# Attention mask for the turned scores: part of the mask seeding of the PSUM score banks moved from TensorE to ScalarE

A Trainium2 kernel in raw Bass, reviewed for correctness before it was run.

## The reference

~~~python
import numpy as np
import jax
import jax.numpy as jnp
def _softmax(x, axis=-1):
    return jax.nn.softmax(x, axis=axis)
def _gelu(x):
    return jax.nn.gelu(x, approximate=True)
def _silu(x):
    return jax.nn.silu(x)
def _sigmoid(x):
    return jax.nn.sigmoid(x)
def _layernorm(x, axis=-1, eps=1e-05):
    m = jnp.mean(x, axis=axis, keepdims=True)
    v = jnp.var(x, axis=axis, keepdims=True)
    return (x - m) / jnp.sqrt(v + eps)
def _scatter_add(tgt, idx, src, axis=0):
    return tgt.at[idx].add(src)
def _segment_sum(src, seg, n):
    return jax.ops.segment_sum(src, seg, n)
kernel_name = 'mk_macaron_d1_jaxref_r8_05fe4f'
def setup_inputs(seed: int=0):
    np.random.seed(seed)
    _w = jnp.asarray
    def _L0_attn_setup():
        import jax, jax.numpy as jnp
        import numpy as np
        D_MODEL = 128
        N_HEADS = 8
        N_KV_HEADS = 4
        HEAD_DIM = D_MODEL // N_HEADS
        N_REP = N_HEADS // N_KV_HEADS
        WINDOW = 128
        SINKS = 4
        ROPE_BASE = 10000.0
        SCALE = 1.0 / np.sqrt(HEAD_DIM)
        def _trigram_dirs():
            t = np.array([[s0, s1, s2] for s0 in (1.0, -1.0) for s1 in (1.0, -1.0) for s2 in (1.0, -1.0)], dtype=np.float32)
            t = t / np.linalg.norm(t, axis=1, keepdims=True)
            return jnp.asarray(t[:N_HEADS])
        def _rope_tables(T):
            inv_freq = 1.0 / ROPE_BASE ** (jnp.arange(0, HEAD_DIM, 2, dtype=jnp.float32) / HEAD_DIM)
            freqs = jnp.arange(T, dtype=jnp.float32)[:, None] * inv_freq[None, :]
            return (jnp.cos(freqs), jnp.sin(freqs))
        def _apply_rope(t, cos, sin):
            t1, t2 = jnp.split(t, 2, axis=-1)
            c = cos[None, None, :, :]
            s = sin[None, None, :, :]
            return jnp.concatenate([t1 * c - t2 * s, t2 * c + t1 * s], axis=-1)
        key = jax.random.key(seed)
        ks = jax.random.split(key, 6)
        B, T = (2, 256)
        std = 0.02
        x = jax.random.normal(ks[0], (B, T, D_MODEL), jnp.float32)
        Wq = jax.random.normal(ks[1], (D_MODEL, N_HEADS * HEAD_DIM), jnp.float32) * std
        Wk = jax.random.normal(ks[2], (D_MODEL, N_KV_HEADS * HEAD_DIM), jnp.float32) * std
        Wv = jax.random.normal(ks[3], (D_MODEL, N_KV_HEADS * HEAD_DIM), jnp.float32) * std
        Wo = jax.random.normal(ks[4], (D_MODEL, D_MODEL), jnp.float32) * std
        head_scales = jax.random.normal(ks[5], (N_HEADS,), jnp.float32) * 0.1
        head_dirs = _trigram_dirs()
        return {'x': x, 'Wq': Wq, 'Wk': Wk, 'Wv': Wv, 'Wo': Wo, 'head_scales': head_scales, 'head_dirs': head_dirs}
    _L0_attn_in = _L0_attn_setup()
    def _L0_ffn_setup():
        import jax, jax.numpy as jnp
        import numpy as np
        import math
        D_MODEL = 128
        N_EXPERTS = 16
        D_FF = 512
        CAP_FACTOR = 1.25
        MIN_CAPACITY = 4
        def _capacity(num_tokens, num_experts):
            cap = math.floor(CAP_FACTOR * num_tokens / num_experts)
            cap += cap % 2
            return max(cap, MIN_CAPACITY)
        def _top1_router(gate_logits, capacity):
            s, e = gate_logits.shape
            probs = jax.nn.softmax(gate_logits, axis=-1)
            top1 = jnp.argmax(gate_logits, axis=-1)
            mask = jax.nn.one_hot(top1, e, dtype=jnp.int32)
            ranks = jnp.cumsum(mask, axis=0) - 1
            mask = mask * (ranks < capacity).astype(jnp.int32)
            rank1 = jnp.sum(mask * ranks, axis=-1)
            ranks_oh = jax.nn.one_hot(rank1, capacity, dtype=probs.dtype)
            weight = mask.astype(probs.dtype) * probs
            combine_weights = weight[:, :, None] * ranks_oh[:, None, :]
            sec_mask = combine_weights > 0
            return (combine_weights, sec_mask)
        key = jax.random.key(seed)
        k1, k2, k3, k4 = jax.random.split(key, 4)
        x = jax.random.normal(k1, (4, 256, D_MODEL), dtype=jnp.float32)
        gate_w = jax.random.normal(k2, (N_EXPERTS, D_MODEL), dtype=jnp.float32) * math.sqrt(0.1 / D_MODEL)
        w1 = jax.random.normal(k3, (N_EXPERTS, D_MODEL, D_FF), dtype=jnp.float32) * (1.0 / math.sqrt(D_MODEL))
        w2 = jax.random.normal(k4, (N_EXPERTS, D_FF, D_MODEL), dtype=jnp.float32) * (1.0 / math.sqrt(D_FF))
        return {'x': x, 'gate_w': gate_w, 'w1': w1, 'w2': w2}
    _L0_ffn_in = _L0_ffn_setup()
    _d = {'L0_attn_x': _L0_attn_in['x'], 'L0_attn_Wq': _L0_attn_in['Wq'], 'L0_attn_Wk': _L0_attn_in['Wk'], 'L0_attn_Wv': _L0_attn_in['Wv'], 'L0_attn_Wo': _L0_attn_in['Wo'], 'L0_attn_head_scales': _L0_attn_in['head_scales'], 'L0_attn_head_dirs': _L0_attn_in['head_dirs'], 'L0_ffn_gate_w': _L0_ffn_in['gate_w'], 'L0_ffn_w1': _L0_ffn_in['w1'], 'L0_ffn_w2': _L0_ffn_in['w2']}
    _x0 = _d['L0_attn_x']
    _d['L0_attn_x'] = jax.random.normal(jax.random.fold_in(jax.random.key(seed), 1), (8, 512, 128), dtype=_x0.dtype)
    del _x0
    return _d
def reference(L0_attn_x, L0_attn_Wq, L0_attn_Wk, L0_attn_Wv, L0_attn_Wo, L0_attn_head_scales, L0_attn_head_dirs, L0_ffn_gate_w, L0_ffn_w1, L0_ffn_w2):
    def _L0_attn_ref(x, Wq, Wk, Wv, Wo, head_scales, head_dirs):
        import jax, jax.numpy as jnp
        import numpy as np
        D_MODEL = 128
        N_HEADS = 8
        N_KV_HEADS = 4
        HEAD_DIM = D_MODEL // N_HEADS
        N_REP = N_HEADS // N_KV_HEADS
        WINDOW = 128
        SINKS = 4
        ROPE_BASE = 10000.0
        SCALE = 1.0 / np.sqrt(HEAD_DIM)
        def _trigram_dirs():
            t = np.array([[s0, s1, s2] for s0 in (1.0, -1.0) for s1 in (1.0, -1.0) for s2 in (1.0, -1.0)], dtype=np.float32)
            t = t / np.linalg.norm(t, axis=1, keepdims=True)
            return jnp.asarray(t[:N_HEADS])
        def _rope_tables(T):
            inv_freq = 1.0 / ROPE_BASE ** (jnp.arange(0, HEAD_DIM, 2, dtype=jnp.float32) / HEAD_DIM)
            freqs = jnp.arange(T, dtype=jnp.float32)[:, None] * inv_freq[None, :]
            return (jnp.cos(freqs), jnp.sin(freqs))
        def _apply_rope(t, cos, sin):
            t1, t2 = jnp.split(t, 2, axis=-1)
            c = cos[None, None, :, :]
            s = sin[None, None, :, :]
            return jnp.concatenate([t1 * c - t2 * s, t2 * c + t1 * s], axis=-1)
        B, T, C = x.shape
        q = (x @ Wq).reshape(B, T, N_HEADS, HEAD_DIM).transpose(0, 2, 1, 3)
        k = (x @ Wk).reshape(B, T, N_KV_HEADS, HEAD_DIM).transpose(0, 2, 1, 3)
        v = (x @ Wv).reshape(B, T, N_KV_HEADS, HEAD_DIM).transpose(0, 2, 1, 3)
        cos, sin = _rope_tables(T)
        q = _apply_rope(q, cos, sin)
        k = _apply_rope(k, cos, sin)
        k = jnp.repeat(k, N_REP, axis=1)
        v = jnp.repeat(v, N_REP, axis=1)
        scores = jnp.einsum('bhtd,bhsd->bhts', q, k) * SCALE
        qp = jnp.einsum('bhtd,hd->bht', q[..., :3], head_dirs)
        kp = jnp.einsum('bhsd,hd->bhs', k[..., :3], head_dirs)
        scores = scores + head_scales[None, :, None, None] * (qp[..., :, None] * kp[..., None, :])
        i = jnp.arange(T)[:, None]
        j = jnp.arange(T)[None, :]
        allowed = (j <= i) & ((j < SINKS) | (j >= i - WINDOW + 1))
        scores = jnp.where(allowed[None, None, :, :], scores, -jnp.inf)
        attn = jax.nn.softmax(scores, axis=-1)
        out = jnp.einsum('bhts,bhsd->bhtd', attn, v)
        out = out.transpose(0, 2, 1, 3).reshape(B, T, C)
        return out @ Wo
    def _L0_ffn_ref(x, gate_w, w1, w2):
        import jax, jax.numpy as jnp
        import numpy as np
        import math
        D_MODEL = 128
        N_EXPERTS = 16
        D_FF = 512
        CAP_FACTOR = 1.25
        MIN_CAPACITY = 4
        def _capacity(num_tokens, num_experts):
            cap = math.floor(CAP_FACTOR * num_tokens / num_experts)
            cap += cap % 2
            return max(cap, MIN_CAPACITY)
        def _top1_router(gate_logits, capacity):
            s, e = gate_logits.shape
            probs = jax.nn.softmax(gate_logits, axis=-1)
            top1 = jnp.argmax(gate_logits, axis=-1)
            mask = jax.nn.one_hot(top1, e, dtype=jnp.int32)
            ranks = jnp.cumsum(mask, axis=0) - 1
            mask = mask * (ranks < capacity).astype(jnp.int32)
            rank1 = jnp.sum(mask * ranks, axis=-1)
            ranks_oh = jax.nn.one_hot(rank1, capacity, dtype=probs.dtype)
            weight = mask.astype(probs.dtype) * probs
            combine_weights = weight[:, :, None] * ranks_oh[:, None, :]
            sec_mask = combine_weights > 0
            return (combine_weights, sec_mask)
        tokens = x.reshape(-1, D_MODEL)
        s = tokens.shape[0]
        capacity = _capacity(s, N_EXPERTS)
        gate_logits = tokens.astype(jnp.float32) @ gate_w.T
        combine_weights, sec_mask = _top1_router(gate_logits, capacity)
        dispatch = jnp.einsum('sec,sd->ecd', sec_mask.astype(tokens.dtype), tokens)
        h = jax.nn.gelu(jnp.einsum('ecd,edf->ecf', dispatch, w1))
        expert_out = jnp.einsum('ecf,efd->ecd', h, w2)
        out = jnp.einsum('sec,ecd->sd', combine_weights.astype(tokens.dtype), expert_out)
        return out.reshape(x.shape)
    x = L0_attn_x
    x = x + 0.5 * _L0_ffn_ref(_layernorm(x, axis=-1), L0_ffn_gate_w, L0_ffn_w1, L0_ffn_w2)
    x = x + _L0_attn_ref(_layernorm(x, axis=-1), L0_attn_Wq, L0_attn_Wk, L0_attn_Wv, L0_attn_Wo, L0_attn_head_scales, L0_attn_head_dirs)
    x = x + 0.5 * _L0_ffn_ref(_layernorm(x, axis=-1), L0_ffn_gate_w, L0_ffn_w1, L0_ffn_w2)
    return x
_drawn_inputs = setup_inputs
def setup_inputs(seed=0):
    import zlib
    import numpy as np
    out = dict(_drawn_inputs(seed))
    spreads = {}
    factors = {'L0_attn_Wq': 8.0,
     'L0_attn_Wk': 8.0,
     'L0_attn_Wv': 8.0,
     'L0_attn_Wo': 8.0,
     'L0_attn_head_scales': 8.0,
     'L0_attn_head_dirs': 8.0}
    for name, (base, spread) in spreads.items():
        noise = np.random.default_rng([zlib.crc32(name.encode()), seed]).standard_normal(out[name].shape)
        drawn = base * np.exp(spread * noise) if base else spread * noise
        out[name] = jnp.asarray(drawn.astype(out[name].dtype))
    for name, factor in factors.items():
        out[name] = (out[name] * factor).astype(out[name].dtype)
    return out
~~~

## The kernel before

This version passed the check below.

Parts that the change does not touch are left out, as marked.

~~~python
from contextlib import ExitStack
import numpy as np
import concourse.bass as bass
from concourse import mybir
F32 = mybir.dt.float32
BF16 = mybir.dt.bfloat16
I32 = mybir.dt.int32
ALU = mybir.AluOpType
ACT = mybir.ActivationFunctionType
X = mybir.AxisListType.X
P = 128
B, T, D = 8, 512, 128
TOKENS = B * T
TILES = TOKENS // P
TB = T // P
H, KV, HD = 8, 4, 16
G = H // KV
SINKS = 4
E, FF = 16, 512
CAP = 320
PAIRS = E // 2
HALF = P // 2
PC = 2 * CAP // P
FC = FF // P
ROW = D + 4
MEAN, RSTD, WEIGHT, TOKEN = D, D + 1, D + 2, D + 3
NOWHERE = 8000.0
EPS = 1e-5
SCALE = 0.25
MASKED = -1e30
PAYS = 4
RG = P // KV
HEADS = H + KV
SINK_FROM = 2
ST = TB - SINK_FROM
def constants():
# ... lines 37 to 67 left out
    addh("window", np.concatenate([prev, own], 1))
    addh("turned_window", np.concatenate([prev.T, own.T], 1))
    prev_sinks = np.where(p[None, :] < SINKS, 0.0, prev)
    addh("window1", np.concatenate([prev_sinks, own], 1))
    addh("turned_window1", np.concatenate([prev_sinks.T, own.T], 1))
    addh("upto", p[:, None] <= p[None, :])
    addh("ones", np.ones((P, P)))
# ... lines 75 to 82 left out
    bf16 = mybir.dt.np(BF16)
    return np.concatenate(list(tabs.values()), 1), at, np.concatenate(list(tabs16.values()), 1).astype(bf16), ath
class Count:
    def __init__(self, sem):
# ... lines 87 to 92 left out
    def value(self):
        at = self.base + self.local
        return at if self.turn is None else self.turn * self.per + at
    def up(self):
        self.local += 1
        return self.value()
class Bank:
    def __init__(self):
        self.last = None
    def take(self, eng, i, sem, reads, wait=lambda eng, s, value: eng.wait_ge(s, value)):
        if self.last is not None:
            s, value, at = self.last
            v = value(at if isinstance(at, int) == isinstance(i, int) else i - 1)
            if not isinstance(v, int) or v > 0:
                wait(eng, s, v)
        self.last = (sem, reads, i)
    def drain(self, eng, i):
        s, value, at = self.last
        eng.wait_ge(s, value(at if isinstance(at, int) else i - 1))
def macaron(nc, x, Wq, Wk, Wv, Wo, head_scales, head_dirs, gate_w, w1, w2, out):
    cf, at, ch, ath = constants()
    cf_d = nc.inline_tensor(cf, "tables")
    ch_d = nc.inline_tensor(ch, "tables16")
    cf_d, ch_d = (a.ap() if hasattr(a, "ap") and callable(a.ap) else a for a in (cf_d, ch_d))
    slots_d = [nc.dram_tensor(f"slots{i}", (E * CAP, ROW), F32, kind="Internal").ap() for i in range(2)]
    x1_d = nc.dram_tensor("x1", (TOKENS, D), F32, kind="Internal").ap()
# ... lines 119 to 126 left out
    with ctx:
        def sb(name, shape, dt=F32):
            return ctx.enter_context(nc.sbuf_tensor(name, shape, dt))
        def sem(name):
            return ctx.enter_context(nc.semaphore(name))
        cft = sb("cft", [P, cf.shape[1]])
        cht = sb("cht", [P, ch.shape[1]], BF16)
        tab = {k: cft[:, a:b] for k, (a, b) in at.items()}
        tab16 = {k: cht[:, a:b] for k, (a, b) in ath.items()}
        ident, identb = tab["ident"], tab16["identb"]
        cos4 = tab["cos"].rearrange("p (t d) -> p t d", t=TB)
        sin4 = tab["sin"].rearrange("p (t d) -> p t d", t=TB)
# ... lines 139 to 211 left out
        sc = [ctx.enter_context(nc.psum_tensor(f"sc{i}", [P, 2, 512], F32)) for i in range(2)]
        b4, b5, b6, b7 = (ctx.enter_context(nc.psum_tensor(f"b{i}", [P, 512], F32)) for i in (4, 5, 6, 7))
        hid = [sc[0][:, 0, 0:CAP], sc[0][:, 1, 0:CAP], sc[1][:, 0, 0:CAP], sc[1][:, 1, 0:CAP]]
        yps = [b6[:, 0:CAP], b7[:, 0:CAP]]
        b7r, b7s, b7v = b7[:, D:2 * D], b7[:, 2 * D:2 * D + H * SINKS], b7[:, 3 * D:4 * D]
# ... lines 217 to 243 left out
        r_based = sem("r_based")
        r_slots = sem("r_slots")
        r_payx = sem("r_payx")
        scattered = [sem(f"scattered{i}") for i in range(PAYS)]
        e_xn = sem("e_xn")
        e_turned = sem("e_turned")
        e_xT = sem("e_xT")
        e_hid = sem("e_hid")
        e_gelu = sem("e_gelu")
        e_yps = [sem("e_yps0"), sem("e_yps1")]
        e_yT = [sem("e_yT0"), sem("e_yT1")]
        e_back = sem("e_back")
        e_rows = sem("e_rows")
        e_scattered = [sem("e_scattered0"), sem("e_scattered1")]
        a_var = sem("a_var")
        a_rstd = sem("a_rstd")
        a_shift = sem("a_shift")
        a_xn = sem("a_xn")
        a_turned = sem("a_turned")
        a_xnT = sem("a_xnT")
        a_qkv = sem("a_qkv")
        a_qkv_copied = sem("a_qkv_copied")
        a_roped = sem("a_roped")
        a_bent = sem("a_bent")
        a_ksink = sem("a_ksink")
        a_vs = sem("a_vs")
        a_vsink = sem("a_vsink")
        qk_turned = sem("qk_turned")
        qk_copied = sem("qk_copied")
        v_copied = sem("v_copied")
        s_ready = sem("s_ready")
        s_maxed = sem("s_maxed")
        sink_ready = sem("sink_ready")
        nm_ready = sem("nm_ready")
        qn_turned = sem("qn_turned")
        qn_copied = sem("qn_copied")
        sinks_cleared = sem("sinks_cleared")
        ps_ready = sem("ps_ready")
        ps_exp = sem("ps_exp")
        st_ready = sem("st_ready")
        st_exp = sem("st_exp")
        pv_ready = sem("pv_ready")
        u_copied = sem("u_copied")
        u_turned = sem("u_turned")
        o_normed = sem("o_normed")
        o_turned = sem("o_turned")
        o_copied = sem("o_copied")
        wo_ready = sem("wo_ready")
        x_added = sem("x_added")
        N_WEIGHTS = 8
        def wait(eng, s, value):
            if not isinstance(value, int) or value > 0:
                eng.wait_ge(s, value)
        def wait_apart(eng, s, value):
            if isinstance(value, int):
                return wait(eng, s, value)
            value = eng.to_reg(value)
            eng.wait_ge(tables_in, 48)
            eng.wait_ge(s, value)
        def has(i, n):
            return not isinstance(i, int) or 0 <= i < n
        def sweep(eng, step, start, lo, hi, stop, counts=()):
            for i in range(start, lo):
# ... lines 307 to 313 left out
            for i in range(hi, stop):
                step(i)
        def sweep2(eng, step, start, lo, hi, stop, counts=()):
            for i in range(start, lo):
                step(i, i // 2, i % 2)
            with eng.Fori(lo // 2, hi // 2) as j:
                for c, per in counts:
                    c.enter(j - lo // 2, per)
                for u in range(2):
                    step(j * 2 + u, j, u)
            for c, per in counts:
                c.leave((hi - lo) // 2)
            for i in range(hi, stop):
                step(i, i // 2, i % 2)
        E_LO, E_HI = 1, PAIRS - 1
        E2_LO, E2_HI = 2, PAIRS - 2
        HALVES = (range(0, TB // 2), range(TB // 2, TB))
        LAST = 2 * B - 1
        def scattered_of(b):
            return scattered[b % PAYS], 16 * TB * ((B + b) // PAYS)
        def tiles(n, k):
            return xall[:, bass.ds(n, k), :]
        def rotate(v, link, u, bb):
            half, h = HD // 2, HEADS
            two = slice(2 * u, 2 * u + 2)
            v.memset(qk[bb % 3][:, two, 0:H, HD:HD + 1], 0.0)
            v.tensor_tensor(roped[:, two], qkv[:, two], cos4[:, two].unsqueeze(2).to_broadcast([P, 2, h, HD]), ALU.mult)
            v.tensor_tensor(rtmp[:, two, :, 0:half], qkv[:, two, :, half:], sin4[:, two, 0:half].unsqueeze(2).to_broadcast([P, 2, h, half]), ALU.mult)
            link(v.tensor_tensor(rtmp[:, two, :, half:], qkv[:, two, :, 0:half], sin4[:, two, half:].unsqueeze(2).to_broadcast([P, 2, h, half]), ALU.mult))
            v.tensor_tensor(qk[bb % 3][:, two, :, 0:HD], roped[:, two], rtmp[:, two], ALU.add).then_inc(a_roped, 1)
        def sink_tile(b, t):
            return b * ST + t - SINK_FROM
        block = ctx.enter_context(nc.Block())
        @block.sync
        def _(sp):
            def load(b):
                wait(sp, x_in[b % 2], 16 * (b // 2))
                sp.dma_start(xall[:, TB * b:TB * (b + 1), :], x_b[b]).then_inc(x_in[b % 2], 16)
            load(0)
            sp.dma_start(cft[:, :], cf_d).then_inc(tables_in, 16)
            sp.dma_start(gw[:, :], gate_w).then_inc(tables_in, 16)
            sp.dma_start(cht[:, :], ch_d).then_inc(tables_in, 16)
            load(1)
            load(2)
            sp.wait_ge(fresh_made, 2)
            for a in range(PAIRS):
                sp.dma_start(slots_p[0][a], fresh[:]).then_inc(fresh_out[0], 16)
            for b in range(3, B):
                load(b)
            for i in range(2):
                sp.dma_start(w1s[i][:, :], w1[i]).then_inc(w1_in[i], 16)
                sp.dma_start(w2s[i][:], w2_e[i]).then_inc(w2_in[i], 16)
            for g in range(G):
                sp.dma_start(wqkv[:, KV * HD * g:KV * HD * (g + 1)].rearrange("p (j d) -> p j d", d=HD),
                             Wq.rearrange("p (j g d) -> p g j d", g=G, d=HD)[:, g]).then_inc(weights_in, 16)
            sp.dma_start(wqkv[:, D:D + KV * HD], Wk).then_inc(weights_in, 16)
            sp.dma_start(wqkv[:, D + KV * HD:2 * D], Wv).then_inc(weights_in, 16)
            sp.dma_start(wo[:, :], Wo).then_inc(weights_in, 16)
            for g in range(G):
                sp.dma_start(dirs[:, KV * g:KV * (g + 1), :],
                             head_dirs.rearrange("(j g) c -> g j c", g=G)[g].unsqueeze(0).to_broadcast([P, KV, 3])).then_inc(weights_in, 16)
            sp.dma_start(hs[:, :], head_scales.unsqueeze(0).to_broadcast([P, H])).then_inc(weights_in, 16)
            sp.dma_start(x1_d, x_rows).then_inc(x_copied, 16)
            def experts(phase):
# ... lines 378 to 382 left out
                def step(p):
# ... lines 384 to 391 left out
                    if last_pair and phase == 1:
                        return
                    nxt = 0 if last_pair else p * 2 + 2
                    sp.wait_ge(e_hid, (g * 2 + 1) * FC)
                    sp.dma_start(w1s[0][:, :], w1[bass.ds(nxt, 1)].rearrange("e p f -> (e p) f")).then_inc(w1_in[0], 16)
# ... lines 397 to 420 left out
        def _(pe):
            mm, turn = nc.tensor.matmul, nc.tensor.transpose
            bank4, bank5, bank6, bank7 = Bank(), Bank(), Bank(), Bank()
            def warm(n, into=sc[1][:, 1, :]):
                for _ in range(n):
                    mm(into, identb, cht[:, 0:512], start=True, stop=True)
# ... lines 427 to 443 left out
            def r_ranks(g, i, g_of, bank, ps, ts=range(TB)):
                n = len(ts)
                pe.wait_ge(r_onehot, g + 1)
                if bank is not None:
                    bank.take(pe, i, r_based, lambda i: g_of(i) + 1)
                mm(ps[:, 0:n * E], tab16["upto"], onehot[:, ts[0]:ts[0] + n].rearrange("p t e -> p (t e)"), start=True, stop=False, skip_group_check=True)
                for t in range(n):
                    last = mm(ps[:, E * (t + 1):E * (n + 1)].rearrange("p (t e) -> p t e", e=E), tab16["ones"],
                              onehot[:, ts[0] + t:ts[0] + t + 1, :].to_broadcast([P, n - t, E]), start=False, stop=(t == n - 1), skip_group_check=True)
                last.then_inc(r_rank, 1)
            def route_step(k):
# ... lines 455 to 462 left out
            def experts(phase):
                g0 = PAIRS * phase
                def turn_in(p):
                    g = p + g0
                    wait(pe, e_rows, (max(g - 2, g0) if isinstance(p, int) else g - 2) * PC)
                    for c in range(PC):
                        pe.wait_ge(e_xn, g * PC + (c + 1))
                        last = turn(b4[:, P * c:P * (c + 1)] if c < 4 else b5[:, 0:P], en[:, c, :], ident)
                    last.then_inc(e_turned, 1)
                def up(p, a):
# ... lines 473 to 488 left out
                def turn_back(p):
# ... lines 490 to 492 left out
                    if has(p + 2, PAIRS):
                        pe.wait_ge(e_xT, g + 3)
                    else:
                        pe.wait_ge(e_rows, g * PC)
                    for c in range(PC):
                        last = turn(b4[:, P * c:P * (c + 1)] if c < 4 else b5[:, 0:P], yT[:, c, :], ident)
                    last.then_inc(e_back, 1)
                def step(p):
# ... lines 501 to 528 left out
            pe.wait_ge(weights_in, 16 * N_WEIGHTS)
            pe.wait_ge(weights_scaled, 1)
            pe.wait_ge(x1_in, 16)
            warm(8)
            def a_turn(bb, b):
                bank6.take(pe, b, a_xnT, lambda b: b + 4)
                for t in range(TB):
                    pe.wait_ge(a_xn, bb * TB + (t + 1))
                    last = turn(b6[:, P * t:P * (t + 1)], an[:, t, :], ident)
                last.then_inc(a_turned, 1)
            def a_project(bb, b, half):
                pe.wait_ge(a_xnT, bb + 1)
                bank6.take(pe, b, a_qkv_copied, lambda b: (b + 2) * 2 + half + 1)
                for u in range(2):
                    last = mm(b6[:, 2 * D * u:2 * D * (u + 1)], anT[:, 2 * half + u, :], wqkv[:, :],
                              start=(u == 0), stop=(u == 1), skip_group_check=True)
                last.then_inc(a_qkv, 1)
            def turn_qk(n, t, bb, b, d):
                pe.wait_ge(a_bent, bb + 1)
                bank4.take(pe, b, qk_copied, lambda b: b * TB + d + 1)
                for i in range(3):
                    last = turn(b4[:, P * i:P * (i + 1)], qk[bb % 3][:, t, KV * i:KV * (i + 1), :].rearrange("p h c -> p (h c)"), ident)
                last.then_inc(qk_turned, 1)
            def turn_qn(n, t, b):
                pe.wait_ge(nm_ready, n + 1)
                bank6.take(pe, b, qn_copied, lambda b: b * TB + t + 1)
                for g in range(G):
                    last = turn(b6[:, P * g:P * (g + 1)], qk[b % 3][:, t, KV * g:KV * (g + 1), :].rearrange("p h c -> p (h c)"), ident)
                last.then_inc(qn_turned, 1)
            def masks(n, t, h, maxed):
                wait(pe, s_maxed, maxed)
                lo = 0 if t else 1
                table = tab16["turned_window1" if t == 1 else "turned_window"].rearrange("p (b q) -> p b q", b=2)
                for jj in range(2):
                    bank = sc[h][:, jj, :].rearrange("p (b g q) -> p b g q", b=2, g=G)
                    mm(bank[:, lo:], identb, table[:, lo:].unsqueeze(2).to_broadcast([P, 2 - lo, G, P]),
                       start=True, stop=False, skip_group_check=True)
            def score(t, j, g):
                lo = 0 if t else P
                rows_j = slice(RG * j, RG * (j + 1))
                bank = sc[j // 2][:, j % 2, :].rearrange("p (g k) -> p g k", g=G)
                return mm(bank[:, g, lo:2 * P], qkT[rows_j, t, P * g:P * (g + 1)],
                          qkT[rows_j, t - 1:t + 1, G * P:] if t else qkT[rows_j, t, G * P:],
                          start=(g == 0), stop=(g == G - 1), skip_group_check=True)
            def turned_score(t, j, kb):
                rows_j = slice(RG * j, RG * (j + 1))
                bank = sc[j // 2][:, j % 2, :].rearrange("p (b g q) -> p b g q", b=2, g=G)
                return mm(bank[:, kb], qkT[rows_j, t - 1 + kb, G * P:], qnT[t % 2][rows_j], start=False, stop=(kb == 1), skip_group_check=True)
            def both_scores(c, tc, k, t, h):
                fresh_half, old_half = has(c, TILES), has(k, TILES)
                if old_half:
                    pe.wait_ge(qn_copied, k + 1)
                    masks(k, t, 1 - h, c * 2 + h if fresh_half else c * 2)
                if fresh_half:
                    pe.wait_ge(qk_copied, c + 1)
                    if c == 1:
                        pe.wait_ge(s_maxed, 1 + h)
                    wait(pe, st_exp, c * 2 - 3 + h)
                for i in range(2):
                    for jj in range(2):
                        if fresh_half:
                            last_s = score(tc, 2 * h + jj, i)
                            if i and jj:
                                last_s.then_inc(s_ready, 1)
                    for jj in range(2):
                        if old_half and (i or t):
                            last_t = turned_score(t, 2 * (1 - h) + jj, i)
                            if i and jj:
                                last_t.then_inc(st_ready, 1)
            def sink_scores(t, b, free):
# ... lines 599 to 613 left out
            def values(n, t):
# ... lines 615 to 617 left out
                pe.wait_ge(st_exp, n * 2 + 2)
                first = 0 if t else 1
                for kb in range(first, 2):
                    for j in range(KV):
# ... lines 622 to 635 left out
            def turn_out(n, b, d, t=0):
                pe.wait_ge(o_normed, n + 1)
                if t >= SINK_FROM:
                    pe.wait_ge(o_copied, n)
                else:
                    bank4.take(pe, b, o_copied, lambda b: b * TB + d + 1)
                turn(b4[:, 3 * P:4 * P], on[:, :], ident).then_inc(o_turned, 1)
# ... lines 643 to 646 left out
            def step(b):
                for t in range(TB):
# ... lines 649 to 685 left out
                    if t == 2 and has(b + 3, B):
                        a_turn(b + 3, b)
                        if b < -1:
                            warm(2 if b == -3 else 5)
                    if t == 3 and has(b - 1, B):
                        r_turn(b - 1 + B, b, lambda i: i - 1 + B, bank6, b6, (b - 1 + B) * TB)
            def closing():
                full, late = LAST - 1, (LAST, LAST + 1)
                turned, logits, ranks = sc[1][:, 0, :], sc[0][:, 0, :], sc[0][:, 1, :]
                bank_t, bank_l, bank_r = Bank(), Bank(), Bank()
                both_scores(TILES, 0, TILES - 1, TB - 1, 0)
# ... lines 697 to 731 left out
        def _(act):
            act.wait_ge(gw_turned, 1)
            nc.scalar.copy(gwT[:, :], b6[:, 0:E]).then_inc(gw_copied, 1)
            def normalise(n0, dst, r, nb, done, which=range(TB)):
                for t in which:
# ... lines 737 to 741 left out
            def r_copy(g, ps=b4, ts=range(TB)):
                act.wait_ge(r_turned, g + 1)
                wait(act, r_logits, min(g, LAST))
                nc.scalar.copy(xnT[:, ts[0]:ts[-1] + 1].rearrange("p t c -> p (t c)"), ps[:, P * ts[0]:P * (ts[-1] + 1)]).then_inc(r_xnT, 1)
            def r_exps(g, ts=range(TB)):
                act.wait_ge(r_diff, g + 1)
                some = slice(ts[0], ts[-1] + 1)
                nc.scalar.activation(lexp[:, some].rearrange("p t e -> p (t e)"), ldiff[:, some].rearrange("p t e -> p (t e)"), ACT.Exp).then_inc(r_exp, 1)
            def r_pay(b, ts=range(TB)):
                act.wait_ge(*scattered_of(b))
                nc.scalar.copy(pay[b % PAYS][:, ts[0]:ts[-1] + 1, 0:D], tiles(b * TB + ts[0], len(ts))).then_inc(r_payx, 1)
            def route_step(k):
                if has(k + 1, B):
# ... lines 755 to 757 left out
                if has(k, B):
                    r_exps(k)
                    act.wait_ge(x_in[k % 2], 16 * (k // 2 + 1))
                    wait(act, scattered[k % PAYS], 16 * TB * (k // PAYS))
                    nc.scalar.copy(pay[k % PAYS][:, :, 0:D], tiles(k * TB, TB)).then_inc(r_payx, 1)
            for k in range(-1, B):
                route_step(k)
            def experts(phase):
# ... lines 766 to 773 left out
                def y_copy(p, a):
                    g = p + g0
                    act.wait_ge(e_yps[a], g + 1)
                    wait(act, e_back, g)
                    nc.scalar.copy(yT[:, :, HALF * a:HALF * (a + 1)], yps[a].rearrange("p (c q) -> p c q", c=PC)).then_inc(e_yT[a], 1)
                def step(p):
                    if has(p, PAIRS):
                        gelus(p, 0)
                    if has(p - 1, PAIRS):
                        y_copy(p - 1, 1)
                    if has(p, PAIRS):
                        gelus(p, 1)
                        y_copy(p, 0)
                sweep(act, step, 0, E_LO, E_HI, PAIRS + 1)
            experts(0)
            nc.scalar.activation(ready[:, 2:3], tab["ident"][:, 0:1], ACT.Exp)
            act.wait_ge(sinks_cleared, 1)
            def a_norm_wait(bb):
                wait_apart(act, a_turned, bb)
                wait_apart(act, a_shift, bb + 1)
            def qkv_copy(bb, half):
                act.wait_ge(a_qkv, bb * 2 + half + 1)
                wait(act, a_roped, bb * 2)
                ps = b6[:, :].rearrange("p (u h d) -> p u h d", u=2, d=HD)
                nc.scalar.copy(qkv[:, 2 * half:2 * half + 2], ps[:, :, 0:H + KV])
                nc.scalar.copy(vall[:, bass.ds(bb * TB + 2 * half, 2)].rearrange("p u k d -> p u (k d)"),
                               b6[:, :].rearrange("p (u c) -> p u c", u=2)[:, :, D + KV * HD:]).then_inc(a_qkv_copied, 1)
            def sums_copy(f):
                act.wait_ge(pv_ready, f + 1)
                wait(act, u_turned, f)
                nc.scalar.copy(ou[:].rearrange("p g q -> p (g q)"), b5[:, 0:G * P]).then_inc(u_copied, 1)
            def out_copy(f):
                act.wait_ge(o_turned, f + 1)
                wait(act, wo_ready, f)
                nc.scalar.copy(oT[:, :], b4[:, 3 * P:4 * P]).then_inc(o_copied, 1)
            def qk_copy(d, td):
                act.wait_ge(qk_turned, d + 1)
                nc.scalar.copy(qkT[:, td, :], b4[:, 0:3 * P]).then_inc(qk_copied, 1)
            def qn_copy(k, t):
                act.wait_ge(qn_turned, k + 1)
                nc.scalar.copy(qnT[t % 2][:].rearrange("p g q -> p (g q)"), b6[:, 0:G * P]).then_inc(qn_copied, 1)
            def exps(k, t, h):
                act.wait_ge(st_ready, k * 2 + h + 1)
                wait(act, pv_ready, k - 1)
                if t:
                    nc.scalar.activation(probs[t % 2][:, 2 * h:2 * h + 2].rearrange("p j b g q -> p j (b g q)"),
                                         sc[h][:], ACT.Exp).then_inc(st_exp, 1)
                else:
                    nc.scalar.activation(probs[0][:, 2 * h:2 * h + 2, 1].rearrange("p j g q -> p j (g q)"),
                                         sc[h][:, :, G * P:2 * G * P], ACT.Exp).then_inc(st_exp, 1)
            def sink_exps(k, t, b):
                act.wait_ge(ps_ready, sink_tile(b, t) + 1)
                wait(act, pv_ready, k - 1)
                nc.scalar.activation(psT[t % 2][:, :], b4[:, 0:G * P], ACT.Exp).then_inc(ps_exp, 1)
            def anT_copy(bb):
                act.wait_ge(a_turned, bb + 1)
                wait(act, a_qkv, bb * 2)
                nc.scalar.copy(anT[:].rearrange("p t c -> p (t c)"), b6[:, :]).then_inc(a_xnT, 1)
            def step(b):
                for t in range(TB):
                    k = b * TB + t
                    d, e, f = k + 2, k - 1, k - 2
                    td, te = (t + 2) % TB, (t - 1) % TB
                    if has(f, TILES):
                        sums_copy(f)
                    if t == 0 and has(b - 2, B):
                        r_copy(b - 2 + B, b6)
                    if has(e, TILES):
                        exps(e, te, 1)
                    if has(k, TILES):
                        qn_copy(k, t)
                    if has(d, TILES):
                        qk_copy(d, td)
                    if t == 1 and has(b + 3, B) and b > -2:
                        a_norm_wait(b + 3)
                        normalise((b + 3) * TB, an, arstd, anbias, a_xn, (0, 1))
                    if t == 3 and has(b - 1, B):
                        r_norm_wait(b - 1 + B)
                        normalise((b - 1) * TB, xn, rstd[0], nbias, r_xn, (0, 1))
                    if has(k, TILES):
                        exps(k, t, 0)
                    if t == 3 and has(b - 1, B):
                        normalise((b - 1) * TB, xn, rstd[0], nbias, r_xn, (2, 3))
                    if has(f, TILES):
                        out_copy(f)
                    if has(k, TILES) and t >= SINK_FROM:
                        sink_exps(k, t, b)
                    if t == 2 and has(b + 3, B):
                        anT_copy(b + 3)
                    if t < 2 and has(b + 2, B):
                        qkv_copy(b + 2, t)
                    if t == 1 and has(b + 3, B):
                        if b <= -2:
                            a_norm_wait(b + 3)
                            normalise((b + 3) * TB, an, arstd, anbias, a_xn, (0, 1))
                        normalise((b + 3) * TB, an, arstd, anbias, a_xn, (2, 3))
                    if t == 0 and has(b - 2, B):
                        r_exps(b - 2 + B)
                        r_pay(b - 2)
            def closing():
                turned = sc[1][:, 0, :]
                sums_copy(TILES - 2)
                r_copy(LAST - 1, b6)
                exps(TILES - 1, TB - 1, 1)
                out_copy(TILES - 2)
                r_exps(LAST - 1)
                sums_copy(TILES - 1)
                r_pay(B - 2)
                r_norm_wait(LAST)
                normalise((B - 1) * TB, xn, rstd[1], nbias, r_xn, HALVES[0])
                out_copy(TILES - 1)
                r_copy(LAST, turned, HALVES[0])
                r_exps(LAST, HALVES[0])
                r_pay(B - 1, HALVES[0])
                r_norm_wait(LAST + 1)
                normalise((B - 1) * TB, xn, rstd[1], nbias, r_xn, HALVES[1])
# ... lines 890 to 897 left out
        def _(dve):
            v = nc.vector
            chain = Count(vec_chain)
            def link(ins, wait=wait):
                ins.then_inc(vec_chain, 1)
                wait(dve, vec_chain, chain.up())
            def mark(ins):
                ins.then_inc(vec_chain, 1)
                return chain.up()
            def need(value):
                wait(dve, vec_chain, value)
# ... lines 909 to 911 left out
            def bn_stats(n0, st, ts):
                for t in ts:
                    ins = v.bn_stats(st[:, t, :], tiles(n0 + t, 1).rearrange("p a d -> p (a d)"))
                mark(ins)
            def aggregate(st, m, ve, done, ts=range(TB)):
                some = slice(ts[0], ts[-1] + 1)
                need(chain.value())
                for t in ts:
                    ins = v.bn_aggr(m[:, t, :], st[:, t, :])
                link(ins)
                v.tensor_scalar(ve[:, some], m[:, some, 1], EPS, None, ALU.add).then_inc(done, 1)
            def means(n0, st, m, ve, done, ts=range(TB)):
# ... lines 924 to 932 left out
            def r_route(g, s, n, before, ps, ts=range(TB)):
# ... lines 934 to 937 left out
                need(largest)
                v.tensor_tensor(ldiff[:, some], logits, lmax[:, some].unsqueeze(2).to_broadcast([P, n_ts, E]), ALU.subtract).then_inc(r_diff, 1)
                dve.wait_ge(r_diff, g + 1)
                candidates = mark(v.scalar_tensor_tensor(cand[:, some], ldiff[:, some], 0.0, tab["descend"].unsqueeze(1).to_broadcast([P, n_ts, E]), ALU.is_equal, ALU.mult))
                need(candidates)
                chosen = mark(v.tensor_reduce(first[:, some], cand[:, some], X, ALU.max))
                need(chosen)
                v.tensor_tensor(onehot[:, some], cand[:, some], first[:, some].unsqueeze(2).to_broadcast([P, n_ts, E]), ALU.is_equal).then_inc(r_onehot, 1)
                wait(dve, scattered[s], before)
                v.tensor_copy(pay[s][:, some, MEAN], mv[n][:, some, 0])
# ... lines 948 to 950 left out
            def r_places(g, ps=b7r, ts=range(TB)):
                n_ts, some = len(ts), slice(ts[0], ts[-1] + 1)
                dve.wait_ge(r_rank, g + 1)
                link(v.tensor_tensor(place[:, some], ps[:, 0:n_ts * E].rearrange("p (t e) -> p t e", e=E),
                                     base[:, :].unsqueeze(1).to_broadcast([P, n_ts, E]), ALU.add))
                v.tensor_tensor(base[:, :], ps[:, n_ts * E:(n_ts + 1) * E], base[:, :], ALU.add).then_inc(r_based, 1)
            def r_own(g, ts=range(TB)):
# ... lines 958 to 960 left out
                v.tensor_reduce(lsum[:, some], lexp[:, some], X, ALU.add)
                return mark(v.tensor_scalar(limit[:, some], first[:, some], -float(CAP), float((E + 1) * CAP), ALU.mult, ALU.add))
            def r_slot(g, s, own, ts=range(TB)):
                some = slice(ts[0], ts[-1] + 1)
# ... lines 965 to 997 left out
            def experts(phase):
# ... lines 999 to 1012 left out
                def add_back(p, u, before):
# ... lines 1014 to 1018 left out
                    for c in range(PC):
                        v.scalar_tensor_tensor(yrow[u][:, c, :], b4[:, P * c:P * (c + 1)] if c < 4 else b5[:, 0:P],
                                               r[:, c, WEIGHT:WEIGHT + 1], r[:, c, 0:D], ALU.mult, ALU.add).then_inc(e_rows, 1)
                def step(p, j, u):
# ... lines 1023 to 1034 left out
            def maxima(n, t, h):
                wait_apart(dve, s_ready, n * 2 + h + 1)
                if not h:
                    wait(dve, nm_ready, n)
                lo = 0 if t else P
                table = tab16["window1" if t == 1 else "window"]
                for i in range(H // 2):
                    jj, g = i // G, i % G
                    head = KV * g + 2 * h + jj
                    ins = v.tensor_tensor_reduce(junk[:, head, lo:], sc[h][:, jj, 2 * P * g + lo:2 * P * (g + 1)], table[:, lo:],
                                                 scale=1.0, scalar=MASKED, op0=ALU.add, op1=ALU.max, accum_out=mx[:, head:head + 1])
                ins.then_inc(s_maxed, 1)
            sinks = b7s.rearrange("p (h s) -> p h s", s=SINKS)
            def least(n, t, b):
                dve.wait_ge(s_maxed, n * 2 + 2)
                nm = qk[b % 3][:, t, 0:H, HD]
                if t >= SINK_FROM:
                    dve.wait_ge(sink_ready, sink_tile(b, t) + 1)
                    link(v.tensor_reduce(nsink[:, :], sinks, X, ALU.max, negate=True))
                    v.scalar_tensor_tensor(nm, mx[:, :], -1.0, nsink[:, :], ALU.mult, ALU.min).then_inc(nm_ready, 1)
                else:
                    v.tensor_scalar(nm, mx[:, :], -1.0, None, ALU.mult).then_inc(nm_ready, 1)
            def sink_keys(b):
                dve.wait_ge(qk_copied, b * TB + 1)
                wait(dve, sink_ready, b * ST)
                wait(dve, ps_ready, b * ST)
                k0 = qkT[:, 0, G * P:G * P + SINKS].unsqueeze(1).to_broadcast([P, KV, SINKS])
                v.tensor_tensor(ksinkb[:, :, 0:SINKS], k0, tab["sink_rows1"].rearrange("p (j s) -> p j s", s=SINKS), ALU.mult)
                v.tensor_tensor(ksink[:, :].rearrange("p (j s) -> p j s", s=SINKS), k0,
                                tab["sink_rows"].rearrange("p (j s) -> p j s", s=SINKS), ALU.mult).then_inc(a_ksink, 1)
            def bend(bb):
                dve.wait_ge(a_roped, bb * 2 + 2)
                q3 = qk[bb % 3][:, :, 0:H, 0:3]
                d4 = dirs[:].unsqueeze(1).to_broadcast([P, TB, H, 3])
                link(v.tensor_tensor(dprod[:], q3, d4, ALU.mult))
                link(v.tensor_reduce(dsum[:], dprod[:], X, ALU.add))
                link(v.tensor_tensor(dscaled[:], dsum[:], hs4[:].rearrange("p g j -> p (g j)").unsqueeze(1).to_broadcast([P, TB, H]), ALU.mult))
                link(v.tensor_tensor(dprod[:], dscaled[:].unsqueeze(3).to_broadcast([P, TB, H, 3]), d4, ALU.mult))
                v.tensor_tensor(q3, q3, dprod[:], ALU.add).then_inc(a_bent, 1)
# ... lines 1074 to 1077 left out
            def output(n):
# ... lines 1079 to 1082 left out
                v.tensor_tensor(on[:, :].rearrange("p (j g d) -> p g j d", g=G, d=HD), o5[:, :, :, 0],
                                rden[:].unsqueeze(3).to_broadcast([P, G, KV, HD]), ALU.mult).then_inc(o_normed, 1)
            def r_means_half(h):
                dve.wait_ge(x_added, (B - 1) * TB + HALVES[h][-1] + 1)
# ... lines 1087 to 1172 left out
        def _(pool):
            gp = nc.gpsimd
            chain = Count(pool_chain)
            def link(ins):
                ins.then_inc(pool_chain, 1)
                pool.wait_ge(pool_chain, chain.up())
            gp.memset(fresh[:, :, 0:TOKEN], 0.0).then_inc(fresh_made, 1)
# ... lines 1180 to 1265 left out
_INS = ["L0_attn_x", "L0_attn_Wq", "L0_attn_Wk", "L0_attn_Wv", "L0_attn_Wo", "L0_attn_head_scales", "L0_attn_head_dirs",
        "L0_ffn_gate_w", "L0_ffn_w1", "L0_ffn_w2"]
def kernel(**inputs):
# ... lines 1269 to 1274 left out
    for name in _INS:
        a = _np.ascontiguousarray(inputs[name])
        arrays[f"in_{name}"] = a
        args.append(nc.dram_tensor(f"in_{name}", a.shape, _mybir.dt.from_np(a.dtype), kind="ExternalInput").ap())
    out = nc.dram_tensor("out", (B, T, D), F32, kind="ExternalOutput").ap()
# ... lines 1280 to 1283 left out
~~~

## The change

The turned (key-major) scores need the window mask in PSUM before the score matmuls accumulate onto it. Until now TensorE placed it with an identity matmul for every tile and both halves. For the second half (`sc[1]`) of every tile with `t > 0`, ScalarE now copies the bf16 table straight into the two banks in `mask_write` and signals `m_written`. TensorE waits on that semaphore and runs only the `start=False` score matmuls, which saves two 512-column matmuls per tile.

~~~diff
--- before.py
+++ after.py
@@ -270,8 +270,9 @@
         a_vsink = sem("a_vsink")
         qk_turned = sem("qk_turned")
         qk_copied = sem("qk_copied")
         v_copied = sem("v_copied")
+        m_written = sem("m_written")
         s_ready = sem("s_ready")
         s_maxed = sem("s_maxed")
         sink_ready = sem("sink_ready")
         nm_ready = sem("nm_ready")
@@ -340,8 +341,10 @@
             v.tensor_tensor(roped[:, two], qkv[:, two], cos4[:, two].unsqueeze(2).to_broadcast([P, 2, h, HD]), ALU.mult)
             v.tensor_tensor(rtmp[:, two, :, 0:half], qkv[:, two, :, half:], sin4[:, two, 0:half].unsqueeze(2).to_broadcast([P, 2, h, half]), ALU.mult)
             link(v.tensor_tensor(rtmp[:, two, :, half:], qkv[:, two, :, 0:half], sin4[:, two, half:].unsqueeze(2).to_broadcast([P, 2, h, half]), ALU.mult))
             v.tensor_tensor(qk[bb % 3][:, two, :, 0:HD], roped[:, two], rtmp[:, two], ALU.add).then_inc(a_roped, 1)
+        def masked_tile(k):
+            return k - 1 - k // TB
         def sink_tile(b, t):
             return b * ST + t - SINK_FROM
         block = ctx.enter_context(nc.Block())
         @block.sync
@@ -555,8 +558,10 @@
                 for g in range(G):
                     last = turn(b6[:, P * g:P * (g + 1)], qk[b % 3][:, t, KV * g:KV * (g + 1), :].rearrange("p h c -> p (h c)"), ident)
                 last.then_inc(qn_turned, 1)
             def masks(n, t, h, maxed):
+                if h and t:
+                    return pe.wait_ge(m_written, masked_tile(n) + 1)
                 wait(pe, s_maxed, maxed)
                 lo = 0 if t else 1
                 table = tab16["turned_window1" if t == 1 else "turned_window"].rearrange("p (b q) -> p b q", b=2)
                 for jj in range(2):
@@ -801,8 +806,17 @@
             def sums_copy(f):
                 act.wait_ge(pv_ready, f + 1)
                 wait(act, u_turned, f)
                 nc.scalar.copy(ou[:].rearrange("p g q -> p (g q)"), b5[:, 0:G * P]).then_inc(u_copied, 1)
+            def mask_write(k, t):
+                if has(k + 1, TILES):
+                    act.wait_ge(s_maxed, 2 * (k + 1) + 2)
+                else:
+                    act.wait_ge(s_maxed, 2 * (k + 1))
+                table = tab16["turned_window1" if t == 1 else "turned_window"].rearrange("p (b q) -> p b q", b=2)
+                for jj in range(2):
+                    ins = nc.scalar.copy(sc[1][:, jj, :].rearrange("p (b g q) -> p b g q", b=2, g=G), table.unsqueeze(2).to_broadcast([P, 2, G, P]))
+                ins.then_inc(m_written, 1)
             def out_copy(f):
                 act.wait_ge(o_turned, f + 1)
                 wait(act, wo_ready, f)
                 nc.scalar.copy(oT[:, :], b4[:, 3 * P:4 * P]).then_inc(o_copied, 1)
@@ -855,8 +869,10 @@
                     if t == 3 and has(b - 1, B):
                         normalise((b - 1) * TB, xn, rstd[0], nbias, r_xn, (2, 3))
                     if has(f, TILES):
                         out_copy(f)
+                    if has(k, TILES) and t:
+                        mask_write(k, t)
                     if has(k, TILES) and t >= SINK_FROM:
                         sink_exps(k, t, b)
                     if t == 2 and has(b + 3, B):
                         anT_copy(b + 3)
~~~

## The check

The check is the build for the chip, then a run in the instruction-level simulator with its race detector on. The run must end, and the outputs must be finite and agree with the reference within bounds. The ways it can end:

A. it passes
B. a data race: two accesses to the same memory (SBUF, PSUM or DRAM) that nothing orders, a PSUM bank conflict among them
C. a semaphore race: a wait that different increments can meet, or an increment or clear that is not ordered with a wait and can change what the wait sees
D. deadlock or hang: instructions wait on each other for ever, whether the build finds the cycle, the simulator stops, or the run times out
E. NaN or inf turns up in an output or on the way
F. wrong values: finite, but they differ from the reference by more than the check allows
G. a read of memory that was never written or still holds another tile's data, or an access out of bounds
H. the build refuses the kernel: no space, an operand or instruction that the hardware rules do not allow, or a check of the builder such as low-precision accumulation
I. the chip stops the program with an error

## The review, before the run

**Order of use in `sc[1]`.** The call with `h=1` writes `score(c)` into `sc[1]` after `wait(pe, st_exp, c * 2 - 3 + h)`, so tile c-2's second half has been read. The `h=0` call after it writes the turned scores of tile k into `sc[1]`. The old wait on `c * 2` and the new `act.wait_ge(s_maxed, 2 * (k + 1) + 2)` agree that tile k+1's maxima come first. Each round is therefore: row scores of tile k+1, DVE maxima, mask of tile k, turned scores of tile k, exps.

**Races.** The mask copy waits for the last DVE read of the bank, which itself follows the PE writes. PE waits `m_written` before its turned scores. The next row scores wait `st_exp`. The dropped PE wait on `s_maxed` is implied through `m_written`. Safe.

**Counts.** `masked_tile(k) + 1` gives 1, 2, 3 for k = 1, 2, 3, then 4 for k = 5, and 31-1-7+1 = 24 for the last tile. ScalarE increments 3 × 8 = 24 times, in tile order. Safe.

**Deadlock.** `exps(k, t, 0)` precedes `mask_write`, so PE has already issued `score(k+1)` for `sc[1]`. Only `maxima(k+1, 1)` remains. It would hang only if DVE, in lines not shown, waits before those maxima for a later ScalarE step such as `qkv_copy`. This is unlikely.

**Build.** The copy is bf16 SBUF to fp32 PSUM, with three free dimensions and the same broadcast that `masks` used. Fine.

**Written-bits (least trust).** The removed matmul had `start=True` over all 512 columns when `t > 0`, so it set every bit itself. The Trainium skill's "PSUM — Partial Sum Buffer" page says ScalarE writes leave the bits alone. It also says a first-flagged matmul clears the whole bank, and that a later unflagged matmul overwrites wherever the bit is clear. `turned_score` uses `start=False`, so it adds to the mask only where the row scores of tile k+1 left bits set.

- k with t = 1 or 2: tile k+1 has t = 2 or 3, `lo = 0`. The two `g` matmuls cover 0:256 and 256:512, so all bits are set. Correct.
- Last tile, k = 31: the previous row scores are tile 31's own, with t = 3. All bits are set. Correct.
- k with t = 3 in batches 0 to 6: tile k+1 has t = 0, so `lo = 0 if t else P` gives `lo = 128`. `start=(g == 0)` clears the bank, and only 128:256 and 384:512 are written. Bits stay clear on 0:128 and 256:384.

`turned_score` views the bank as `(b g q)`. Columns 0:128 are (kb 0, g 0) and 256:384 are (kb 1, g 0). There the score replaces the ScalarE mask; g = 1 accumulates correctly. So j = 2, 3 with g = 0 (model heads 4 and 6) lose the whole window and causal mask for 7 × 128 queries. The guard `if h and t:` excludes t = 0, but the partial coverage comes from the next tile and strikes t = 3.

**What that does to values.** The row maximum `nm` is taken over allowed keys only, so an unmasked forbidden key can have a positive exponent. With the weights scaled by 8, q and k have deviation about 1.8 and the directions have norm 8, so `qp` and `kp` have deviation about 14.5. The bias is `head_scales` (about 0.8) × qp × kp, on the order of 100.

Half the queries should find a larger score among the 128 forbidden keys. A gap of 5 in `kp` times a `head_scales*qp` of 20 is already 100. Exp in fp32 overflows above about 88. Over 1792 query-head pairs some overflow is nearly certain: `probs` gets inf, the row sum becomes inf, and inf × 1/inf is NaN. With unusually small scales for both heads the result would be finite but wrong.

Chances: A 3%, B 3%, C 1%, D 5%, E 66%, F 18%, G 2%, H 1%, I 1%.

Forecast: E

## The result

The version produced NaN or inf.

~~~text
NonfiniteError: dt.float32@sc1_set:[[1024, 128], [1, 1024]]_acted has 35 nonfinite elements, 0.026702880859375%
~~~

## The repair

A later version passed the same check. Against the failing version:

~~~diff
--- before.py
+++ after.py
@@ -337,19 +337,19 @@
         def rotate(v, link, u, bb):
             half, h = HD // 2, HEADS
             two = slice(2 * u, 2 * u + 2)
             v.memset(qk[bb % 3][:, two, 0:H, HD:HD + 1], 0.0)
             v.tensor_tensor(roped[:, two], qkv[:, two], cos4[:, two].unsqueeze(2).to_broadcast([P, 2, h, HD]), ALU.mult)
             v.tensor_tensor(rtmp[:, two, :, 0:half], qkv[:, two, :, half:], sin4[:, two, 0:half].unsqueeze(2).to_broadcast([P, 2, h, half]), ALU.mult)
             link(v.tensor_tensor(rtmp[:, two, :, half:], qkv[:, two, :, 0:half], sin4[:, two, half:].unsqueeze(2).to_broadcast([P, 2, h, half]), ALU.mult))
             v.tensor_tensor(qk[bb % 3][:, two, :, 0:HD], roped[:, two], rtmp[:, two], ALU.add).then_inc(a_roped, 1)
         def masked_tile(k):
-            return k - 1 - k // TB
+            return k - k // TB
         def sink_tile(b, t):
             return b * ST + t - SINK_FROM
         block = ctx.enter_context(nc.Block())
         @block.sync
         def _(sp):
             def load(b):
                 wait(sp, x_in[b % 2], 16 * (b // 2))
                 sp.dma_start(xall[:, TB * b:TB * (b + 1), :], x_b[b]).then_inc(x_in[b % 2], 16)
             load(0)
@@ -553,19 +553,19 @@
                     last = turn(b4[:, P * i:P * (i + 1)], qk[bb % 3][:, t, KV * i:KV * (i + 1), :].rearrange("p h c -> p (h c)"), ident)
                 last.then_inc(qk_turned, 1)
             def turn_qn(n, t, b):
                 pe.wait_ge(nm_ready, n + 1)
                 bank6.take(pe, b, qn_copied, lambda b: b * TB + t + 1)
                 for g in range(G):
                     last = turn(b6[:, P * g:P * (g + 1)], qk[b % 3][:, t, KV * g:KV * (g + 1), :].rearrange("p h c -> p (h c)"), ident)
                 last.then_inc(qn_turned, 1)
             def masks(n, t, h, maxed):
-                if h and t:
+                if h and t < TB - 1:
                     return pe.wait_ge(m_written, masked_tile(n) + 1)
                 wait(pe, s_maxed, maxed)
                 lo = 0 if t else 1
                 table = tab16["turned_window1" if t == 1 else "turned_window"].rearrange("p (b q) -> p b q", b=2)
                 for jj in range(2):
                     bank = sc[h][:, jj, :].rearrange("p (b g q) -> p b g q", b=2, g=G)
                     mm(bank[:, lo:], identb, table[:, lo:].unsqueeze(2).to_broadcast([P, 2 - lo, G, P]),
                        start=True, stop=False, skip_group_check=True)
             def score(t, j, g):
@@ -802,25 +802,24 @@
                 ps = b6[:, :].rearrange("p (u h d) -> p u h d", u=2, d=HD)
                 nc.scalar.copy(qkv[:, 2 * half:2 * half + 2], ps[:, :, 0:H + KV])
                 nc.scalar.copy(vall[:, bass.ds(bb * TB + 2 * half, 2)].rearrange("p u k d -> p u (k d)"),
                                b6[:, :].rearrange("p (u c) -> p u c", u=2)[:, :, D + KV * HD:]).then_inc(a_qkv_copied, 1)
             def sums_copy(f):
                 act.wait_ge(pv_ready, f + 1)
                 wait(act, u_turned, f)
                 nc.scalar.copy(ou[:].rearrange("p g q -> p (g q)"), b5[:, 0:G * P]).then_inc(u_copied, 1)
             def mask_write(k, t):
-                if has(k + 1, TILES):
-                    act.wait_ge(s_maxed, 2 * (k + 1) + 2)
-                else:
-                    act.wait_ge(s_maxed, 2 * (k + 1))
+                act.wait_ge(s_maxed, 2 * (k + 1) + 2)
+                lo = 0 if t else 1
                 table = tab16["turned_window1" if t == 1 else "turned_window"].rearrange("p (b q) -> p b q", b=2)
                 for jj in range(2):
-                    ins = nc.scalar.copy(sc[1][:, jj, :].rearrange("p (b g q) -> p b g q", b=2, g=G), table.unsqueeze(2).to_broadcast([P, 2, G, P]))
+                    ins = nc.scalar.copy(sc[1][:, jj, :].rearrange("p (b g q) -> p b g q", b=2, g=G)[:, lo:],
+                                         table[:, lo:].unsqueeze(2).to_broadcast([P, 2 - lo, G, P]))
                 ins.then_inc(m_written, 1)
             def out_copy(f):
                 act.wait_ge(o_turned, f + 1)
                 wait(act, wo_ready, f)
                 nc.scalar.copy(oT[:, :], b4[:, 3 * P:4 * P]).then_inc(o_copied, 1)
             def qk_copy(d, td):
                 act.wait_ge(qk_turned, d + 1)
                 nc.scalar.copy(qkT[:, td, :], b4[:, 0:3 * P]).then_inc(qk_copied, 1)
             def qn_copy(k, t):
@@ -864,19 +863,19 @@
                     if t == 3 and has(b - 1, B):
                         r_norm_wait(b - 1 + B)
                         normalise((b - 1) * TB, xn, rstd[0], nbias, r_xn, (0, 1))
                     if has(k, TILES):
                         exps(k, t, 0)
                     if t == 3 and has(b - 1, B):
                         normalise((b - 1) * TB, xn, rstd[0], nbias, r_xn, (2, 3))
                     if has(f, TILES):
                         out_copy(f)
-                    if has(k, TILES) and t:
+                    if has(k, TILES) and t < TB - 1:
                         mask_write(k, t)
                     if has(k, TILES) and t >= SINK_FROM:
                         sink_exps(k, t, b)
                     if t == 2 and has(b + 3, B):
                         anT_copy(b + 3)
                     if t < 2 and has(b + 2, B):
                         qkv_copy(b + 2, t)
                     if t == 1 and has(b + 3, B):
                         if b <= -2:
~~~

## Which parts matter

Each of these was run through the same check:

- the repair without its part at lines 811 to 817 (from `if has(k + 1, TILES):`) of the failing version: passed the check
- only the part of the repair at lines 346 to 346 (from `return k - 1 - k // TB`) of the failing version: deadlocked ("DeadlockException: Deadlock detected! / simulate(): machine quiescent with 8 timeline(s) still parked — deadlock: /   core 0 I-197: parked on SemWait { wait: SyncWait { sync_type: semaphore, id: 186, ant_name: Some("x_added"), wait_mode: sem_ge_imm, wait_value: Some(4), wait_reg: None }, receive_overhead_ns: 0 }")
- only the part of the repair at lines 562 to 562 (from `if h and t:`) of the failing version: failed with a data race ("PsumBankConflict: PSUM bank conflict (core 0): PE WRITE(sc1) and the earlier DVE READ(sc1) both use PSUM bank 2, partitions 0-31, and nothing orders them: the earlier instruction is DVE instruction #436 and engine PE is only synchronized with DVE instructions through #430. Two engines may not access one 2048-byte PSUM bank within the same 32-partition quadrant at the same time, reads included and whether or not their bytes overlap (here partitions 0-127 on DVE and 0-127 on PE): the bank is one single-ported RAM per partition and the hardware does not arb")
- only the part of the repair at lines 873 to 873 (from `if has(k, TILES) and t:`) of the failing version: failed with a data race ("PsumBankConflict: PSUM bank conflict (core 0): PE WRITE(sc1) and the earlier Activation WRITE(sc1) both use PSUM bank 2, partitions 0-31, and nothing orders them: the earlier instruction is Activation instruction #168 and engine PE is only synchronized with Activation instructions through #165. Two engines may not access one 2048-byte PSUM bank within the same 32-partition quadrant at the same time, reads included and whether or not their bytes overlap (here partitions 0-127 on Activation and 0-127 on PE): the bank is one single-ported RAM per partition ")
- the repair without its part at lines 346 to 346 (from `return k - 1 - k // TB`) of the failing version: failed with a data race ("PsumBankConflict: PSUM bank conflict (core 0): PE WRITE(sc1) and the earlier DVE READ(sc1) both use PSUM bank 2, partitions 0-31, and nothing orders them: the earlier instruction is DVE instruction #436 and engine PE is only synchronized with DVE instructions through #430. Two engines may not access one 2048-byte PSUM bank within the same 32-partition quadrant at the same time, reads included and whether or not their bytes overlap (here partitions 0-127 on DVE and 0-127 on PE): the bank is one single-ported RAM per partition and the hardware does not arb")
- the repair without its part at lines 562 to 562 (from `if h and t:`) of the failing version: failed with a data race ("PsumBankConflict: PSUM bank conflict (core 0): PE WRITE(sc1) and the earlier Activation WRITE(sc1) both use PSUM bank 2, partitions 0-31, and nothing orders them: the earlier instruction is Activation instruction #168 and engine PE is only synchronized with Activation instructions through #165. Two engines may not access one 2048-byte PSUM bank within the same 32-partition quadrant at the same time, reads included and whether or not their bytes overlap (here partitions 0-127 on Activation and 0-127 on PE): the bank is one single-ported RAM per partition ")

## Why

**The fault.** `mask_write` seeds `sc[1]` from ScalarE, and `turned_score` then accumulates with `start=False`. The removed mask matmul had `start=True`. For `t > 0` it wrote all 512 columns of each bank, so it also set the written bits there. A ScalarE copy sets none. The turned scores therefore depend on the bits that the previous row scores left in `sc[1]`.

The waits fix which row scores those are. PE writes `score(c)` into a half once the exps of tile c-2 are done (`st_exp, c * 2 - 3 + h`). `mask_write(k)` waits for `2 * (k + 1) + 2`, the maxima of tile k+1. So, for every tile but the last, the last row scores before tile k's mask are those of tile k+1.

- If tile k has t = 1 or 2, tile k+1 has `lo = 0`. The two `g` matmuls cover columns 0:256 and 256:512, and every bit is set.
- If tile k has t = 3 and is not the last tile, tile k+1 has t = 0 and `lo = 0 if t else P` gives 128. The `start=(g == 0)` matmul clears the bank, and only 128:256 and 384:512 are written.

In the `(b g q)` view, 0:128 and 256:384 are the two key blocks of g = 0. There the turned score replaces the mask instead of adding to it. The first such tile is k = 3, followed by k = 4 with t = 0.

By the reference, each query at t = 3 has 128 window keys out of the 256 in these two blocks. That leaves 128 × 128 × 2 heads = 32768 elements without a mask. The maximum subtracted in `least` was taken with the mask applied, so a forbidden key can have a positive exponent, and fp32 Exp overflows above about 88.

The message fits. The pattern `[[1024, 128], [1, 1024]]` is the whole of `sc[1]`, which `exps` reads only in its `if t:` branch with h = 1. And 35 of 131072 elements is 0.0267 %.

**The repair.** Three lines act as one change:

- `if h and t < TB - 1:` gives t = 3 back to the PE mask with `start=True`, and hands t = 0 to ScalarE.
- `if has(k, TILES) and t < TB - 1:` makes ScalarE write for the same tiles.
- `return k - k // TB` renumbers them: 0, 1, 2 for k = 0, 1, 2, then 3 for k = 4.

After this, every ScalarE-seeded tile is followed by a tile with t = 1, 2 or 3, whose row scores set all bits. This is a cure: the mask is really added.

The runs of parts show what happens when the three lines disagree (the new numbering and PE guard with the old ScalarE guard was not run):

- **Only the new numbering.** At tile 1, PE's `masks` waits for `m_written` 2 ahead of the turned scores that raise `st_ready`. ScalarE has signalled only tile 1, and its `exps(1, 1)`, which waits for that `st_ready`, stands ahead of `mask_write(2)`. Neither moves. The chain is read from the code; the message prints only a waiter on `x_added`.
- **New PE guard with the old numbering** (two runs). `masked_tile(0) + 1` is 0, so PE does not wait at tile 0 and meets DVE's read of `sc1`.
- **New ScalarE guard with the old PE guard** (two runs). At t = 0 both engines write the mask with nothing between them.

Tying these messages to tile 0 is a reading of the code; the tool names no tile.

The rewrite at lines 811 to 817 is not needed, since the repair without it passed. For t = 0 the extra columns that the full-width copy fills are ones that `exps` does not read, and tile k+1 always exists for t < 3.

**Not settled.** The message names no tile. That t = 3 is at fault follows from the bit rule, and from the repair passing with t = 1 and 2 still seeded by ScalarE. Leaving t = 0 on PE as well, with matching guards and numbering, should also work; not run.

## On a chip

It would do harm on a chip too: the g = 0 scores would silently replace the mask, and the result would be overflow or wrong attention with no error raised. This rests on the skill page on PSUM: ScalarE writes leave the written bits alone, and an unflagged matmul overwrites where an earlier first matmul left the bit clear.

## The review in hindsight

The review was right in letter and cause. The deciding step was to ask, for each t, which matmul had last touched `sc[1]` and which columns it had covered: "tile k+1 has t = 0, so `lo = 0 if t else P` gives `lo = 128`". It took the order of use from the waits on `st_exp` and `s_maxed` instead of assuming that a tile's own row scores come just before its mask.

It also saw that `if h and t:` excludes the wrong tile, since the gap comes from the next tile and strikes t = 3. The repair moves exactly that boundary.

The estimate of the score sizes then separated E from F. By its message, whose name ends in `_acted`, the tool seems to have stopped at the Exp output, before the row sum and the inf × 1/inf that the review followed. The count of 24 increments agrees with the code. The race analysis reads as sound, but the run stopped at the nonfinite values and did not confirm it to the end.

## What to carry to other kernels

When a PSUM seed moves from a `start=True` matmul to ScalarE or VectorE, the written bits no longer come with the seed. For every trip, find the last matmul group that used the bank before the seed and check that it wrote every column, in every 32-partition quadrant, that the later `start=False` matmuls add to, boundary trips with a narrower output above all. If a trip is taken out of such a scheme, check that the writer's guard, the waiter's guard and the semaphore numbering still agree: here, changing any one of the three alone, or either of the two pairs that were run, gave a deadlock or a bank conflict.
